# A change to a kernel

A Trainium2 kernel in raw Bass. Each change is traced through the code before it is run; then its result is given, and at the end why.

## The inputs

From the reference program:

~~~python
kernel_name = 'mk_early_fusion_d1_tok_img512_r4_a5b0e1'
~~~

The reference program's inputs, by name, type and shape:

~~~text
x: float32 [8, 32, 32, 29]
txt: float32 [8, 512, 128]
L0_tok_W: float32 [29, 128]
L0_attn_gamma: float32 [128]
L0_attn_beta: float32 [128]
L0_attn_Wq: float32 [128, 128]
L0_attn_bq: float32 [128]
L0_attn_Wk: float32 [128, 128]
L0_attn_bk: float32 [128]
L0_attn_Wv: float32 [128, 128]
L0_attn_bv: float32 [128]
L0_attn_Wpos: float32 [128, 128]
L0_attn_u_bias: float32 [8, 16]
L0_attn_v_bias: float32 [8, 16]
L0_attn_Wo: float32 [128, 128]
L0_attn_bo: float32 [128]
L0_ffn_Wr: float32 [128, 8]
L0_ffn_br: float32 [8]
L0_ffn_W1: float32 [8, 128, 512]
L0_ffn_W2: float32 [8, 128, 512]
L0_ffn_W3: float32 [8, 512, 128]
~~~

## The kernel

This version passes the check below. Parts that the changes do not touch are left out, as marked.

~~~python
from contextlib import ExitStack
import numpy as np
import concourse.bass as bass
from concourse import mybir
F32 = mybir.dt.float32
F16 = mybir.dt.float16
I32 = mybir.dt.int32
U32 = mybir.dt.uint32
ACT = mybir.ActivationFunctionType
ALU = mybir.AluOpType
AX = mybir.AxisListType
ds = bass.ds
P = 128
B = 8
S_IMG, S_TXT = 1024, 512
S = S_IMG + S_TXT
D = 128
NH, DH = 8, 16
UNITS = B * NH
F_IN = 29
NE = 8
HID = 512
CH = 512
NT = S // P
NC = S // CH
TC = CH // P
# ... lines 27 to 33 stand in the diff
QSCALE = float(1.0 / np.sqrt(np.float32(D)))
WSCALE = 64.0
# ... lines 36 to 42 stand in the diff
class Chain:
    def __init__(self, eng, sem, base=0):
        self.eng, self.sem, self.base, self.n = eng, sem, base, 0
    def add(self, ins):
        ins.then_inc(self.sem, 1)
        self.n += 1
    def settle(self):
        self.eng.wait_ge(self.sem, self.base + self.n)
    def settle_apart(self):
        self.settle()
        self.eng.sem_inc(self.sem, 1)
# ... lines 54 to 56 left out
def setup_block(nc, ctx, io, g):
    with ExitStack() as c:
        def sb(name, shape, dt=F32):
            return c.enter_context(nc.sbuf_tensor(name, shape, dt))
        def sem(name):
            return ctx.enter_context(nc.semaphore(name))
# ... lines 63 to 72 left out
        s_in, s_wt, s_rb, s_chain, s_wp, s_out, s_bd = (
            sem(n) for n in ("su_in", "su_wt", "su_rb", "su_chain", "su_wp", "su_out", "su_bd"))
        loads = [
# ... lines 76 to 82 left out
        with nc.Block() as block:
            @block.sync
            def _(sp):
# ... lines 86 to 88 left out
                for part, w in enumerate((wph, wpl, wph)):
                    rows = slice(part * DH, (part + 1) * DH)
                    sp.dma_start(io.WP3[0:NH, rows, :], w[:, :, :].rearrange("p a k -> p (a k)")).then_inc(s_out, 16)
                    sp.dma_start(io.WP3[NH, rows, :], w[0:DH, :, :].rearrange("p a k -> p (a k)")).then_inc(s_out, 16)
                sp.wait_ge(s_out, 16 * 6)
            @block.tensor
            def _(pe):
                pe.wait_ge(s_in, 16 * len(loads))
# ... lines 97 to 104 left out
            def _(dve):
                ch = Chain(dve, s_chain)
                dve.wait_ge(s_in, 16 * len(loads))
# ... lines 108 to 110 left out
                half = D // 2
# ... lines 112 to 120 left out
                dve.tensor_scalar(bd[:, :], hm[:, :], tmp[:, 2:3], None, ALU.mult).then_inc(s_bd, 1)
# ... lines 122 to 126 left out
def embed_block(nc, ctx, io, g):
    def kept(name, shape, dt=F32):
        return ctx.enter_context(nc.sbuf_tensor(name, shape, dt))
# ... lines 130 to 135 left out
    with ExitStack() as c:
        def sb(name, shape, dt=F32):
            return c.enter_context(nc.sbuf_tensor(name, shape, dt))
        def bank(name):
            return c.enter_context(nc.psum_tensor(name, [P, CH], F32))
        def sem(name):
            return ctx.enter_context(nc.semaphore(name))
# ... lines 143 to 167 left out
        s_out = [sem(f"em_out_stored{p}") for p in range(2)]
        links = 2 * (2 * NT + 3)
# ... lines 170 to 176 left out
        with nc.Block() as block:
            @block.sync
            def _(sp):
                def load(b):
                    sp.dma_start(x8[:, :, :], io.x[ds(b, 1)].rearrange("o a c f -> (o a c) f").rearrange(
                        "(t p) f -> p t f", p=P)).then_inc(s_x, 16)
                    sp.dma_start(h[:, 8:12, :], io.txt[ds(b, 1)].rearrange("o s d -> (o s) d").rearrange(
                        "(t p) d -> p t d", p=P)).then_inc(s_x, 16)
                def turn(b, p, nth, ahead, here):
# ... lines 186 to 193 left out
                    if here:
                        sp.wait_ge(s_lo, NC * (b + 2))
                        for t, parts in ((0, (hi[p], hi[p], lo[p])), (1, (hi[p], lo[p], hi[p]))):
                            dst = io.QK[ds(NH * b, NH), t, :, :]
                            for part, w in enumerate(parts):
                                sp.dma_start(dst[:, part * DH:(part + 1) * DH, :], w[:, t, :]).then_inc(s_out[p], 16)
                        sp.wait_ge(s_vs, NC * (b + 1) + 1)
                        sp.dma_start(io.VS[ds(NH * b, NH)].rearrange("h p n -> p h n"),
                                     vals[p][:, :, :, :].rearrange("p h t w -> p h (t w)")).then_inc(s_out[p], 16)
# ... lines 203 to 206 left out
                for p in range(2):
                    sp.sem_inc(s_out[p], 16 * 7)
                all_turns(sp, turn)
                for p in range(2):
                    sp.wait_ge(s_out[p], 16 * 7 * (B // 2 + 1))
            @block.gpsimd
            def _(pool):
# ... lines 214 to 229 left out
            def _(pe):
# ... lines 231 to 266 left out
            def _(act):
                act.sem_inc(s_full, 1)
                def turn(b, p, nth, ahead, here):
# ... lines 270 to 275 left out
                    if here:
                        for k in range(NC):
# ... lines 278 to 281 left out
                            act.activation(xn[:, cols], b_z[:, :], ACT.Identity, bias=g.beta[:, 0:1],
                                           scale=g.gamma[:, 0:1]).then_inc(s_xn, 1)
# ... lines 284 to 289 left out
                            for dst in (full, hi[p]):
                                act.activation(dst[:, 0, cols], b_q[:, :], ACT.Identity, bias=g.bqs[:, 0:1],
                                               scale=QSCALE)
# ... lines 293 to 296 left out
            def _(dve):
# ... lines 298 to 302 left out
                def turn(b, p, nth, ahead, here):
# ... lines 304 to 325 left out
                    dve.sem_inc(s_h0, 1)
                    for n, (src, dst) in enumerate(((h, z), (z, z2[1 - p]))):
# ... lines 328 to 343 left out
                        dve.sem_inc(s_z if n else s_hread, 1)
# ... lines 345 to 351 left out
    after = {"R": (5, 7, 9), "RC": (7, 9, 11), "X": (10, 12, 14, 16), "XC": (11, 13, 15, 17), "EV": (14, 26),
             "PV": (5, 9, 13, 17, 21, 25, 29), "NM": (32,), "GUARD": (34,)}
# ... lines 354 to 356 left out
        for _ in range(min(count, NT * NC - m)):
# ... lines 358 to 377 left out
LINKS_PREP = 2 * 4
def attend_block(nc, ctx, io, g):
    with ExitStack() as c:
        def sb(name, shape, dt=F32):
            return c.enter_context(nc.sbuf_tensor(name, shape, dt))
        def bank(name):
            return c.enter_context(nc.psum_tensor(name, [P, CH], F32))
        def sem(name):
            return ctx.enter_context(nc.semaphore("at_" + name))
        def pair(name, shape, dt=F32):
            return [sb(f"{name}{p}", shape, dt) for p in range(2)]
# ... lines 389 to 408 left out
        s_nm, s_guard, s_blank = sem("nm"), sem("guard"), sem("blank_rows")
        s_cxout, s_cxfree, s_apart = sem("cx_stored"), sem("cx_free"), sem("apart")
        s_sums, s_copied, s_cx, s_vchain, s_af, s_ah, s_dt, s_hi = (sem(n) for n in ("sums", "context_copied", "context", "vector_chain", "turned", "turned_hi", "diag", "diag_hi"))
        order = unit_order()
# ... lines 413 to 448 left out
        def turned(pe, k, p, use):
            pe.wait_ge(s_sread, use + 1)
# ... lines 451 to 454 left out
        def diagonal(pe, j, p, use):
            pe.wait_ge(s_sread, use + 1)
# ... lines 457 to 464 left out
        def premax(pe, m, p, v):
# ... lines 466 to 468 left out
            rows = slice(t * P, (t + 1) * P)
# ... lines 470 to 482 left out
            for i, (x, y, w, r, rows_out) in enumerate(pieces):
                ins = pe.matmul(out[0:rows_out, x - lo:y - lo], w, r, start=False, stop=(i == len(pieces) - 1))
            ins.then_inc(s_pre, 1)
        def turns(eng, body, batch_end):
            with eng.Fori(0, B) as b:
                with eng.Fori(0, NH // HEADS) as hp:
                    for n in range(HEADS):
                        p, head = n % 2, hp * HEADS + n
                        u = b * NH + head
                        body(p=p, u=u, q=1 - p, v=u + 1, loads=b * (NH // 2) + hp * (HEADS // 2) + n // 2 + 1 + p,
                             use=b * SHARED_B + hp * (HEADS * SHARED) + SHARED * (n + 1), head=head,
                             links=b * (NH * LINKS_PREP) + hp * (HEADS * LINKS_PREP) + LINKS_PREP * (n + 1))
                batch_end(b)
        with nc.Block() as block:
            @block.sync
            def _(sp):
                def load(q, v, head):
                    sp.dma_start(k3[q][0:PART, :], io.QK[ds(v, 1), 1].rearrange("o r s -> (o r) s")).then_inc(s_load[q], 16)
                    sp.dma_start(q3[q][0:PART, :], io.QK[ds(v, 1), 0].rearrange("o r s -> (o r) s")).then_inc(s_load[q], 16)
                    sp.dma_start(wp3[q][0:PART, :], io.WP3[ds(head, 1)].rearrange("o r s -> (o r) s")).then_inc(s_load[q], 16)
                    sp.dma_start(vo[q][:, :], io.VS[ds(v, 1)].rearrange("o r s -> (o r) s")).then_inc(s_load[q], 16)
                def guard(q, use):
                    sp.wait_ge(s_sread, use + SHARED + 1)
                    sp.dma_start(q3[q][GUARD_ROW:P, :], nmh[:, :]).then_inc(s_guard, 16)
                blank_rows = io.XS.rearrange("(u a r) d -> u a (r d)", u=UNITS, a=16)
                sp.wait_ge(s_clear, 2)
                load(0, 0, 0)
                sp.dma_start(io.QK[UNITS], io.QK[0]).then_inc(s_ahead, 16)
                sp.dma_start(io.VS[UNITS], io.VS[0]).then_inc(s_ahead, 16)
                guard(0, 0)
                sp.wait_ge(s_clear, 8)
                def body(p, u, q, v, loads, use, head, links):
                    sp.wait_ge(s_pv, u * GROUPS + 2)
                    load(q, v, head + 1)
                    guard(q, use)
                    sp.dma_start(blank_rows[ds(u, 1)].rearrange("o a n -> (o a) n"),
                                 io.blank[p].rearrange("(a r) d -> a (r d)", a=16)).then_inc(s_blank, 16)
                turns(sp, body, lambda b: sp.wait_ge(s_ahead, 32))
                sp.wait_ge(s_guard, 16 * (UNITS + 1))
                sp.wait_ge(s_blank, 16 * UNITS)
            @block.tensor
            def _(pe):
                pe.sem_inc(s_pv, 2)
                pe.wait_ge(g.s_tables, 16 * 5)
                def step(kind, n, p, u, q, v, loads, use):
# ... lines 528 to 531 left out
                    elif kind == "R":
                        if n == 0:
                            pe.wait_ge(s_load[q], loads * 64)
                        turned(pe, n, q, use + n)
                    elif kind == "X":
                        if n < NC:
                            pe.wait_ge(s_a, v * NC + n + 1)
                        diagonal(pe, n, q, use + 3 + n)
                    elif kind == "PRE":
                        if n % 9 == 0:
                            pe.wait_ge(s_dg, v * 4 + n // 9 + 1)
                        premax(pe, n, q, v)
                    elif kind == "GUARD":
                        pe.wait_ge(s_nm, v + 1)
                        pe.wait_ge(s_sread, use + 8)
                        pe.transpose(shared[0][0:NT, 0:P], nm[:, :], g.ident[:, :]).then_inc(s_shared, 1)
                for kind, n in PREPARE:
                    step(kind, n, None, None, 0, 0, 1, 0)
                def body(p, u, q, v, loads, use, head, links):
                    for kind, n in order:
                        step(kind, n, p, u, q, v, loads, use)
                def batch_end(b):
                    pe.wait_ge(s_evac, (b + 1) * (NH * NC) + 1)
                    pe.wait_ge(s_sread, b * SHARED_B + SHARED * (NH + 1) + 1)
                    for k in range(NC):
                        for what in (1, 0):
                            if k:
# ... lines 559 to 567 left out
            def _(act):
                act.sem_inc(s_exp, 3)
                act.sem_inc(s_cxfree, 1)
                act.wait_ge(s_clear, 8)
                def leading(kind, n, q, v):
                    if kind == "RC":
                        act.wait_ge(s_af, v * NC + n + 1)
                        act.activation(ah[q][:, n * CH + 1:(n + 1) * CH + 1], af[:, n, :], ACT.Identity).then_inc(s_ah, 1)
                    elif kind == "XC":
                        act.wait_ge(s_dt, v * 4 + n + 1)
                        act.activation(dgh[q][:, 3 * n:3 * n + 3, :], dt[:, n, :].rearrange("p (t x) -> p t x", t=3),
                                       ACT.Identity).then_inc(s_hi, 1)
                for kind, n in PREPARE:
                    leading(kind, n, 0, 0)
                def body(p, u, q, v, loads, use, head, links):
                    for kind, n in order:
                        leading(kind, n, q, v)
                        if kind == "S":
                            act.wait_ge(s_score, u * STEPS + n + 1)
                            if n % TC == 0:
                                act.wait_ge(s_pv, u * GROUPS + n // TC + 1)
                            act.activation(pt[:, (4 * ((GROUPS * p + n // TC) % 2)) + n % TC, :], score[n % 3][:, :],
                                           ACT.Exp).then_inc(s_exp, 1)
                def batch_end(b):
                    act.wait_ge(s_cxfree, b + 1)
                    for k in range(NC):
                        cols = slice(k * CH, (k + 1) * CH)
                        act.wait_ge(s_sums, b * NC + k + 1)
                        act.activation(sums[:, cols], shared[1][:, :], ACT.Identity).then_inc(s_copied, 1)
                        act.wait_ge(s_shared, b * SHARED_B + SHARED * (NH + 1) + k + 1)
                        act.activation(cx[:, cols], shared[0][:, :], ACT.Identity).then_inc(s_copied, 1)
                    act.wait_ge(s_copied, (b + 1) * (2 * NC))
                    act.sem_inc(s_sread, NC)
                turns(act, body, batch_end)
            @block.vector
            def _(dve):
# ... lines 604 to 614 left out
                dve.sem_inc(s_sread, 1)
                dve.sem_inc(s_max, 2)
                dve.sem_inc(s_evac, 1)
                dve.wait_ge(g.s_tables, 16 * 5)
                def step(ch, kind, n, p, u, q, v, use, head):
                    if kind == "R":
                        cols = slice(n * CH, (n + 1) * CH)
                        dve.wait_ge(s_shared, use + n + 1)
                        dve.scalar_tensor_tensor(ta[:, n, :], shared[0][:, :], g.rb[:, 0, head], rot[:, 0, cols],
                                                 ALU.add, ALU.mult)
                        dve.scalar_tensor_tensor(tb[:, n, :], shared[1][:, :], g.rb[:, 1, head], rot[:, 1, cols],
                                                 ALU.add, ALU.mult).then_inc(s_sread, 1)
                    elif kind == "X":
                        dve.wait_ge(s_shared, use + 3 + n + 1)
# ... lines 629 to 634 left out
                        dve.wait_ge(s_sread, use + 3 + n + 2)
                        dve.sem_inc(s_dt, 1)
# ... lines 637 to 643 left out
                    elif kind == "GUARD":
                        dve.wait_ge(s_shared, use + 8)
                        dve.tensor_copy(nmh[:, :], shared[0][0:NT, 0:P]).then_inc(s_sread, 1)
                    elif kind == "EV":
                        k = n
                        dve.wait_ge(s_pv, u * GROUPS + 3 * k + 3 + 2)
                        dve.tensor_copy(osb[:, ds(head[1], 1), k * CH:(k + 1) * CH].rearrange("p o s -> p (o s)"),
                                        o_bank[:, :]).then_inc(s_evac, 1)
                ch = Chain(dve, s_vchain)
                for kind, n in PREPARE:
                    step(ch, kind, n, None, None, 0, 0, 0, slice(0, 1))
                assert ch.n == LINKS_PREP
                def body(p, u, q, v, loads, use, head, links):
                    ch = Chain(dve, s_vchain, links)
                    for kind, n in order:
                        h = (None, head) if kind == "EV" else ds(head + 1, 1)
                        step(ch, kind, n, p, u, q, v, use, h)
                def batch_end(b):
                    for k in range(NC):
                        cols = slice(k * CH, (k + 1) * CH)
# ... lines 664 to 666 left out
                        dve.tensor_tensor(cx[:, cols], cx[:, cols], sums[:, cols], ALU.mult).then_inc(s_cx, 1)
                turns(dve, body, batch_end)
            @block.gpsimd
            def _(pool):
                def step(kind, n, q, v, use):
                    if kind == "R":
                        pool.wait_ge(s_sread, use + n + 2)
                        pool.tensor_tensor(af[:, n, :], ta[:, n, :], tb[:, n, :], ALU.add).then_inc(s_af, 1)
                    elif kind == "RC":
                        cols = slice(n * CH + 1, (n + 1) * CH + 1)
                        pool.wait_ge(s_ah, v * NC + n + 1)
                        pool.tensor_tensor(al[q][:, cols], af[:, n, :], ah[q][:, cols], ALU.subtract).then_inc(s_a, 1)
                    elif kind == "XC":
                        pool.wait_ge(s_hi, v * 4 + n + 1)
                        pool.tensor_tensor(dgl[q][:, 3 * n:3 * n + 3, :], dt[:, n, :].rearrange("p (t x) -> p t x", t=3),
                                           dgh[q][:, 3 * n:3 * n + 3, :], ALU.subtract).then_inc(s_dg, 1)
                pool.wait_ge(s_clear, 8)
                for kind, n in PREPARE:
                    step(kind, n, 0, 0, 0)
                def body(p, u, q, v, loads, use, head, links):
                    for kind, n in order:
                        step(kind, n, q, v, use)
                def batch_end(b):
                    pool.wait_ge(s_cx, (b + 1) * (2 * NC))
                    pool.sem_inc(s_apart, 1)
                    pool.dma_start(io.CT[ds(b, 1)].rearrange("o p s -> (o p) s"), cx[:, :]).then_inc(s_cxout, 16)
                    pool.wait_ge(s_cxout, 16 * (b + 1))
                    pool.sem_inc(s_cxfree, 1)
                turns(pool, body, batch_end)
                pool.wait_ge(s_apart, B)
def project_block(nc, ctx, io, g):
    with ExitStack() as c:
        def sb(name, shape, dt=F32):
            return c.enter_context(nc.sbuf_tensor(name, shape, dt))
        def bank(name):
            return c.enter_context(nc.psum_tensor(name, [P, CH], F32))
        def sem(name):
            return ctx.enter_context(nc.semaphore("pr_" + name))
# ... lines 705 to 714 left out
        s_const, s_o, s_hb, s_h1, s_var, s_std, s_xn, s_xt, s_xts, s_lg, s_lgr, s_chain = (
            sem(n) for n in ("const", "o_ready", "h_bias", "h1_done", "var", "std", "xn_done", "xt_ready",
                             "xt_copied", "logit_ready", "logit_read", "chain"))
        s_in, s_out = ([sem(f"{n}{k}") for k in range(NC)] for n in ("in", "stored"))
        links = 4
# ... lines 720 to 729 left out
        with nc.Block() as block:
            @block.sync
            def _(sp):
# ... lines 733 to 737 left out
                def load(b, k):
                    sp.dma_start(ct[k][:, :], contexts[ds(b, 1), k].rearrange("o p s -> (o p) s")).then_inc(s_in[k], 16)
                    sp.dma_start(h0[k][:, :, :], tokens[ds(b, 1), k].rearrange(
                        "o p t d -> (o p) t d")).then_inc(s_in[k], 16)
                def turn(r, k, nth, has):
                    if has(NC + 1) and has(1):
                        sp.wait_ge(s_h1, r + 2)
                        load(nth + 1 + (k == NC - 1), (k + 1) % NC)
                    if has(0):
                        sp.wait_ge(s_xn, r + 1)
                        sp.dma_start(io.H1[ds(r, 1)].rearrange("o p n -> (o p) n"),
                                     h1[k][:, :, :].rearrange("p t d -> p (t d)")).then_inc(s_out[k], 16)
                        sp.dma_start(io.XN[ds(r, 1)].rearrange("o p n -> (o p) n"),
                                     xn[k][:, :, :].rearrange("p t d -> p (t d)")).then_inc(s_out[k], 16)
                for k in range(NC):
                    sp.sem_inc(s_out[k], 32)
                    load(0, k)
                all_turns(sp, turn)
                for k in range(NC):
                    sp.wait_ge(s_out[k], 32 * (B + 1))
            @block.gpsimd
            def _(pool):
                pool.wait_ge(s_const, 48)
                with pool.Fori(0, B) as b:
                    for k in range(NC):
                        pool.wait_ge(s_in[k], 32 * (b + 1))
                        pool.tensor_tensor(h0[k][:, :, :], h0[k][:, :, :],
                                           bob[:, :].unsqueeze(1).to_broadcast([P, TC, D]), ALU.add).then_inc(s_hb, 1)
            @block.tensor
            def _(pe):
                pe.wait_ge(s_const, 48)
                def turn(r, k, nth, has):
                    before, ahead = (k - 1) % NC, (k + 2) % NC
                    if has(2):
                        pe.wait_ge(s_in[ahead], 32 * (nth + 1 + (k > 0)))
                        if has(-1):
                            pe.wait_ge(s_h1, r)
# ... lines 775 to 778 left out
                    if has(-1):
                        pe.wait_ge(s_xts, r)
# ... lines 781 to 785 left out
                    if has(0):
                        pe.wait_ge(s_xn, r + 1)
                        if has(-NC):
                            pe.wait_ge(s_xts, r - NC + 1)
                        for t in range(TC):
                            ins = pe.transpose(b_t[k][:, t * P:(t + 1) * P], xn[k][:, t, :], g.ident[:, :])
                        ins.then_inc(s_xt, 1)
                all_turns(pe, turn)
            @block.scalar
            def _(act):
                def turn(r, k, nth, has):
# ... lines 797 to 800 left out
                    if has(0):
                        act.wait_ge(s_xt, r + 1)
                        if has(-NC):
                            act.wait_ge(s_lg, r - NC + 1)
                        act.activation(xnt[k][:, :], b_t[k][:, :], ACT.Identity).then_inc(s_xts, 1)
                all_turns(act, turn)
            @block.vector
            def _(dve):
                dve.sem_inc(s_lgr, 1)
                dve.wait_ge(s_const, 48)
                def turn(r, k, nth, has):
# ... lines 812 to 816 left out
                    if has(1):
# ... lines 818 to 820 left out
                        dve.wait_ge(s_out[j], 32 * (nth + 1 + (k == NC - 1)))
                        dve.tensor_tensor(h1[j][:, :, :], b_o[j][:, :].rearrange("p (t d) -> p t d", t=TC),
                                          h0[j][:, :, :], ALU.add).then_inc(s_h1, 1)
                        dve.wait_ge(s_h1, r + 2)
# ... lines 825 to 832 left out
                    else:
                        dve.sem_inc(s_chain, 3)
# ... lines 835 to 842 left out
                    else:
                        dve.sem_inc(s_chain, 1)
# ... lines 845 to 853 left out
def route_block(nc, ctx, io, g):
    g.wh, g.wl = (ctx.enter_context(nc.sbuf_tensor(n, [P, 2, NE, HID], F16)) for n in ("w12_hi", "w12_lo"))
    g.w3 = ctx.enter_context(nc.sbuf_tensor("w3", [P, NE, TC, D], F32))
    g.s_w = ctx.enter_context(nc.semaphore("expert_weights"))
    with ExitStack() as c:
        def sb(name, shape, dt=F32):
            return c.enter_context(nc.sbuf_tensor(name, shape, dt))
        def sem(name):
            return ctx.enter_context(nc.semaphore("ro_" + name))
        w12 = sb("w12", [P, 2, NE, HID])
        s_w12, s_whi = sem("w12_in"), sem("w12_hi_done")
        rank, index, before = sb("rank", [P, NE]), sb("index", [P, SLOTS]), sb("before", [P, NE, NE])
        tri, ones, last = sb("tri", [P, P]), sb("ones", [P, P]), sb("last", [P, 1])
        l2, key, oh0, oh1 = (sb(n, [P, NG, NE]) for n in ("l2", "key", "oh0", "oh1"))
        sa, sbb = sb("scan_a", [P, NG, NE]), sb("scan_b", [P, NG, NE])
        v0, v1, r0, r1, gap, ex, den, s0, s1, e0, e1, imax, posf = (
            sb(n, [P, NG]) for n in ("v0", "v1", "r0", "r1", "gap", "ex", "den", "s0", "s1", "e0", "e1", "imax",
                                     "posf"))
        cnt = sb("cnt", [P, 2, NE])
        full = sb("fullm", [P, 2, NE])
# ... lines 874 to 880 stand in the diff
        token, meta = sb("token", [P, NG]), sb("meta", [P, NG, 2])
        rows, idx = [sb(f"rows{i}", [P, TC, ROW]) for i in range(RING)], [sb(f"idx{i}", [P, TC], I32) for i in range(RING)]
        bc, bp = (c.enter_context(nc.psum_tensor(n, [P, CH], F32)) for n in ("bc", "bp"))
        s_in, s_v, s_cnt, s_gap, s_ex, s_tp, s_pre, s_fix, s_fixed, s_pos = (
# ... lines 885 to 888 left out
        with nc.Block() as block:
            @block.sync
            def _(sp):
# ... lines 892 to 904 left out
                sp.dma_start(g.w3[:, :, :, :], io.W3.rearrange("e (c k) d -> k e c d", k=P)).then_inc(g.s_w, 16)
# ... lines 906 to 913 left out
            def _(act):
# ... lines 915 to 917 left out
                act.activation(g.wh[:, :, :, :], w12[:, :, :, :], ACT.Identity, scale=WSCALE).then_inc(s_whi, 1)
            @block.tensor
            def _(pe):
# ... lines 921 to 926 left out
                pe.matmul(bp[:, NE:2 * NE], ones[:, :], sa[:, NG - 1, :], start=True, stop=True).then_inc(s_pre, 1)
            @block.vector
            def _(dve):
                ch = Chain(dve, s_v)
                def do(ins):
                    ch.add(ins)
                    ch.settle()
# ... lines 934 to 985 left out
                while step < NG:
                    ch.add(dve.tensor_copy(dst[:, 0:step, :], src[:, 0:step, :]))
                    ch.add(dve.tensor_tensor(dst[:, step:NG, :], src[:, step:NG, :], src[:, 0:NG - step, :], ALU.add))
                    ch.settle()
                    src, dst, step = dst, (sa if dst is sbb else sbb), 2 * step
                assert src is sbb
                do(dve.tensor_copy(sa[:, :, :], sbb[:, :, :]))
# ... lines 993 to 1007 stand in the diff
                do(dve.tensor_reduce(posf[:, :], key[:, :, :], AX.X, ALU.add))
                do(dve.tensor_copy(g.pos[:, :], posf[:, :]))
                dve.sem_inc(s_pos, 1)
                do(dve.tensor_tensor(cmp_s[:, :, :], index[:, :].unsqueeze(2).to_broadcast([P, SLOTS, NE]),
                                     end[:, :].unsqueeze(1).to_broadcast([P, SLOTS, NE]), ALU.is_ge))
                do(dve.tensor_reduce(tef[:, :], cmp_s[:, :, :], AX.X, ALU.add))
                do(dve.tensor_scalar(tef[:, :], tef[:, :], float(NE - 1), None, ALU.min))
# ... lines 1015 to 1019 left out
            def _(pool):
                pool.wait_ge(s_pos, 1)
                with pool.Fori(0, NR // RING) as i:
                    for p in range(RING):
                        r = RING * i + p
                        pool.wait_ge(s_row[p], 32 * (i + 1))
                        pool.sem_inc(s_apart, 1)
                        pool.tensor_copy(idx[p][:, :], g.pos[:, ds(r * TC, TC)]).then_inc(s_idx, 1)
                        pool.tensor_copy(rows[p][:, :, 2 * D:ROW], meta[:, ds(r * TC, TC), :]).then_inc(s_idx, 1)
                        pool.wait_ge(s_idx, 2 * r + 2)
                        pool.sem_inc(s_apart, 1)
                        for t in range(TC):
                            pool.indirect_dma_start(io.XS, bass.IndirectOffsetOnAxis(idx[p][:, t:t + 1], 0),
                                                    rows[p][:, t, :], None).then_inc(s_sc[p], 16)
# ... lines 1034 to 1036 left out
def expert_block(nc, ctx, io, g):
    with ExitStack() as c:
        def sb(name, shape, dt=F32):
            return c.enter_context(nc.sbuf_tensor(name, shape, dt))
        def bank(name):
# ... lines 1042 to 1059 stand in the diff
        start = UNROLL
        loops = (SLOTS - start - UNROLL + 1) // UNROLL
        rest = start + UNROLL * loops
        def all_turns(eng, turn, experts=None):
            def several(s, count, turn_of):
# ... lines 1065 to 1071 left out
            several(1, start - 1, lambda n, e: fixed(1 + n, e))
            with eng.Fori(0, loops) as i:
                several(UNROLL * i + start, UNROLL, lambda n, e: turn(i, start + n, lambda k: True, e))
            several(rest, SLOTS - rest, lambda n, e: fixed(rest + n, e))
            fixed(SLOTS, experts(SLOTS - 1, 1) if experts else None)
# ... lines 1077 to 1086 stand in the diff
                    if has(UNROLL - 1):
                        if has(-1):
                            sp.wait_ge(s_place, s)
                        load(i, m + UNROLL - 1)
                for m in range(UNROLL - 2):
# ... lines 1092 to 1096 left out
                for b in range(B):
                    sp.dma_start(out[b * copies:(b + 1) * copies, :],
                                 io.OUT[b * copies:(b + 1) * copies, :]).then_inc(s_final, 16)
                sp.wait_ge(s_final, 16 * B + 1)
            @block.gpsimd
            def _(pool):
                def turn(i, m, has, e):
# ... lines 1104 to 1121 stand in the diff
                pe.wait_ge(g.s_w, 16)
# ... lines 1123 to 1151 stand in the diff
                    return [pe.snap(r, min_val=0, max_val=NE - 1) for r in registers[:count]]
                all_turns(pe, turn, experts)
            @block.scalar
            def _(act):
# ... lines 1156 to 1197 stand in the diff
    def dram(name, shape, dt=F32):
        return nc.dram_tensor(name, shape, dt, kind="Internal").ap()
    io.H0 = dram("h0_rows", (B, P, NT, D))
    io.QK = dram("qk_parts", (UNITS + 1, 2, PART, S), F16)
    io.VS = dram("v_rows", (UNITS + 1, P, NT * VW))
    io.WP3 = dram("wpos_parts", (NH + 1, PART, 2 * D), F16)
# ... lines 1204 to 1210 stand in the diff
            return ctx.enter_context(nc.sbuf_tensor(name, shape, dt))
        g = Names()
        g.ident, g.ident16 = sb("ident_sb", [P, P]), sb("ident16_sb", [P, P], F16)
        g.wt = sb("wt", [P, 4, D])
        g.bqs, g.bk, g.gamma, g.beta = (sb(n, [P, 1]) for n in ("bqs", "bk_sb", "gamma_sb", "beta_sb"))
        g.rb = sb("rb", [P, 2, NH + 1])
        g.lg = sb("logits", [P, NG, NE])
        g.pos = sb("pos", [P, NG], I32)
# ... lines 1219 to 1221 left out
def tables():
# ... lines 1223 to 1249 left out
    c = {
        "pe_tok": pe[:S_IMG],
        "tabs": np.stack(tabs),
        "rot": rot.astype(np.float32),
        "ident": np.eye(P, dtype=np.float32),
        "ident16": np.eye(P, dtype=np.float16),
        "mask1": np.repeat((row < col).astype(np.float32)[:, None], 3, 1),
        "mask2": np.repeat((row > col).astype(np.int32)[:, None], 3, 1),
        "head_mask": heads,
        "pick": pick,
        "token": (np.arange(NG)[None, :] * P + row).astype(np.float32),
        "blank": np.concatenate([np.zeros((2 * BLANK, ROW - 1), np.float32),
                                 (TOKENS + np.arange(2 * BLANK, dtype=np.float32))[:, None]], 1).reshape(2, BLANK, ROW),
        "last": last,
        "tri": (row < np.arange(P)[None, :]).astype(np.float32),
        "ones": np.ones((P, P), np.float32),
        "rank": np.broadcast_to(NE - np.arange(NE, dtype=np.float32), (P, NE)).copy(),
        "index": np.broadcast_to(np.arange(SLOTS, dtype=np.float32), (P, SLOTS)).copy(),
        "before": np.broadcast_to((np.arange(NE)[None, :] < np.arange(NE)[:, None]).astype(np.float32),
                                  (P, NE, NE)).copy(),
# ... lines 1270 to 1280 left out
    arrays, io = {}, Names()
# ... lines 1282 to 1285 left out
        vars(io)[name] = nc.dram_tensor(f"in_{name}", a.shape, mybir.dt.from_np(a.dtype), kind="ExternalInput").ap()
    io.out = nc.dram_tensor("out", (B, S, D), F32, kind="ExternalOutput").ap()
# ... lines 1288 to 1290 left out
~~~

## The check

Each version is built for the chip and then run in the instruction-level simulator with its race detector on. The run must end, and the outputs must be finite and agree with the reference within bounds. A version can fail by a data race, a semaphore race, a deadlock, NaN or inf, wrong values, a read of memory that it has not written, or a refusal by the build. The simulator fills memory that was never written with NaN and refuses most reads of bytes that still belong to an earlier tile. The race detector takes semaphore waits and drains, with what follows from them, as order. Queue order serves between TensorE's matmuls and transposes, except in the row-tile case below; on another engine it does not order a compute instruction's write after an earlier compute instruction's read, whatever the distance. It also counts as data races, when nothing orders them, two engines on one PSUM bank and 32-partition quadrant, reads included; two matmuls from different row tiles of one tiling mode into one bank and quadrant; and two Pool instructions in which different Q7 cores both read or both write the same 16 partitions, the cores being counted from each operand's start partition. A wait on an engine's compute instruction covers its earlier compute instructions. Most reads of SBUF or PSUM bytes last written under another tensor's name are refused, padding included.

## Change 1, to the kernel above

~~~diff
--- before.py
+++ after.py
@@ -27,7 +27,9 @@
 NG = B * NT
 NR = B * NC
 TOKENS = B * S
-SLOTS = NG + NE
+SW = 2
+WIDE = SW * P
+SLOTS = NG // SW + NE
 PART = 3 * DH
 GUARD_ROW = P - 1
 EPS = 1e-5
@@ -36,7 +38,7 @@
 HEADS = 4
 UNROLL = 8
 ROW = 2 * D + 2
-BLANK = SLOTS * P // UNITS
+BLANK = SLOTS * WIDE // UNITS
 RING = 4
 VW = 2 * DH
 DW = P + 1
@@ -874,7 +876,7 @@
         drop, kept = sb("drop", [P, 2]), sb("kept", [P, 2])
         dsel = sb("dsel", [P, 2, NE])
         tot, nt, start, end, base = (sb(n, [P, NE]) for n in ("tot", "ntile", "start", "end", "base"))
-        cmp_t, cmp_s, bsel = sb("cmp_t", [P, NE, NG]), sb("cmp_s", [P, SLOTS, NE]), sb("bsel", [P, NE, NE])
+        cmp_t, cmp_s, bsel = sb("cmp_t", [P, NE, NG // SW]), sb("cmp_s", [P, SLOTS, NE]), sb("bsel", [P, NE, NE])
         tef = sb("tef", [P, SLOTS])
         cxl = sb("cxl", [P, 2])
         h1l, xnl = sb("h1l", [P, D]), sb("xnl", [P, D])
@@ -993,15 +995,15 @@
                 dve.sem_inc(s_tp, 1)
                 dve.wait_ge(s_pre, 2)
                 do(dve.tensor_copy(tot[:, :], bp[:, NE:2 * NE]))
-                do(dve.tensor_scalar(posf[:, :], index[:, 0:NG], float(P), None, ALU.mult))
-                do(dve.tensor_tensor(cmp_t[:, :, :], tot[:, :].unsqueeze(2).to_broadcast([P, NE, NG]),
-                                     posf[:, :].unsqueeze(1).to_broadcast([P, NE, NG]), ALU.is_gt))
+                do(dve.tensor_scalar(posf[:, 0:NG // SW], index[:, 0:NG // SW], float(WIDE), None, ALU.mult))
+                do(dve.tensor_tensor(cmp_t[:, :, :], tot[:, :].unsqueeze(2).to_broadcast([P, NE, NG // SW]),
+                                     posf[:, 0:NG // SW].unsqueeze(1).to_broadcast([P, NE, NG // SW]), ALU.is_gt))
                 do(dve.tensor_reduce(nt[:, :], cmp_t[:, :, :], AX.X, ALU.add))
                 do(dve.tensor_tensor(bsel[:, :, :], before[:, :, :], nt[:, :].unsqueeze(1).to_broadcast([P, NE, NE]),
                                      ALU.mult))
                 do(dve.tensor_reduce(start[:, :], bsel[:, :, :], AX.X, ALU.add))
                 do(dve.tensor_tensor(end[:, :], start[:, :], nt[:, :], ALU.add))
-                do(dve.tensor_scalar(base[:, :], start[:, :], float(P), -1.0, ALU.mult, ALU.add))
+                do(dve.tensor_scalar(base[:, :], start[:, :], float(WIDE), -1.0, ALU.mult, ALU.add))
                 do(dve.tensor_tensor(base[:, :], bp[:, 0:NE], base[:, :], ALU.add))
                 do(dve.tensor_tensor(key[:, :, :], sa[:, :, :], over_g(base[:, :]), ALU.add))
                 do(dve.tensor_tensor(key[:, :, :], key[:, :, :], oh0[:, :, :], ALU.mult))
@@ -1042,18 +1044,19 @@
             return c.enter_context(nc.psum_tensor(name, [P, CH], F32))
         def sem(name):
             return ctx.enter_context(nc.semaphore("ex_" + name))
-        rows = [sb(f"ex_rows{i}", [P, ROW]) for i in range(UNROLL)]
-        xth, xtl = ([sb(f"ex_{n}{i}", [P, P], F16) for i in range(2)] for n in ("xth", "xtl"))
-        h1s, pr, gl = ([sb(f"ex_{n}{i}", [P, HID]) for i in range(2)] for n in ("h1s", "pr", "gl"))
-        y = [sb(f"ex_y{i}", [P, D]) for i in range(2)]
-        place = [sb(f"ex_place{i}", [P, 1], I32) for i in range(2)]
-        b_x, b_y = bank("b_x"), bank("b_y")
+        rows = [sb(f"ex_rows{i}", [P, SW, ROW]) for i in range(UNROLL)]
+        xth, xtl = ([sb(f"ex_{n}{i}", [P, WIDE], F16) for i in range(2)] for n in ("xth", "xtl"))
+        h1s, pr = ([sb(f"ex_{n}{i}", [P, CH]) for i in range(2)] for n in ("h1s", "pr"))
+        gl = [[sb(f"ex_gl{i}_{j}", [P, CH]) for j in range(2)] for i in range(2)]
+        y = [sb(f"ex_y{i}", [P, SW, D]) for i in range(2)]
+        place = [sb(f"ex_place{i}", [P, SW], I32) for i in range(2)]
+        b_x, b_y = bank("b_x"), [bank(f"b_y{i}") for i in range(2)]
         b1, b2 = ([bank(f"{n}{i}") for i in range(2)] for n in ("b1_", "b2_"))
         s_xt, s_xth, s_xts, s_h, s_h1, s_pr, s_gl, s_y, s_ys, s_place, s_apart, s_final = (
             sem(n) for n in ("xt_ready", "xt_hi", "xt_lo", "h_ready", "h1_copied", "product", "gelu", "y_ready",
                              "y_done", "place", "apart", "final"))
         s_x, s_out = [sem(f"rows{i}_in") for i in range(UNROLL)], [sem("y0_stored"), sem("y1_stored")]
-        def half(i, m):
+        def pair(i, m):
             return m % 2, UNROLL // 2 * i + m // 2
         def quarter(i, m):
             return m % UNROLL, i + m // UNROLL
@@ -1077,10 +1080,10 @@
         with nc.Block() as block:
             @block.sync
             def _(sp):
-                xs = io.XS.rearrange("(s p) d -> s p d", p=P)
+                xs = io.XS.rearrange("(s t p) d -> s p t d", t=SW, p=P)
                 def load(i, m):
                     n, _ = quarter(i, m)
-                    sp.dma_start(rows[n][:, :], xs[ds(UNROLL * i + m, 1)].rearrange("o p d -> (o p) d")).then_inc(
+                    sp.dma_start(rows[n][:, :, :], xs[ds(UNROLL * i + m, 1)].rearrange("o p t d -> (o p) t d")).then_inc(
                         s_x[n], 16)
                 def turn(i, m, has, e):
                     s = UNROLL * i + m
@@ -1104,18 +1107,19 @@
                     s = UNROLL * i + m
                     if has(-1):
                         n, _ = quarter(i, m - 1)
-                        p, _ = half(i, m - 1)
-                        pool.wait_ge(s_ys, s + 1)
+                        p, _ = pair(i, m - 1)
+                        pool.wait_ge(s_ys, s + 2)
                         pool.sem_inc(s_apart, 1)
-                        pool.tensor_copy(place[p][:, :], rows[n][:, 2 * D + 1:ROW]).then_inc(s_place, 1)
+                        pool.tensor_copy(place[p][:, :], rows[n][:, :, 2 * D + 1]).then_inc(s_place, 1)
                         pool.wait_ge(s_place, s)
                         pool.sem_inc(s_apart, 1)
-                        pool.indirect_dma_start(io.OUT, bass.IndirectOffsetOnAxis(place[p][:, 0:1], 0),
-                                                y[p][:, :], None).then_inc(s_out[p], 16)
+                        for t in range(SW):
+                            pool.indirect_dma_start(io.OUT, bass.IndirectOffsetOnAxis(place[p][:, t:t + 1], 0),
+                                                    y[p][:, t, :], None).then_inc(s_out[p], 16)
                 all_turns(pool, turn)
                 pool.wait_ge(s_apart, 2 * SLOTS)
                 for p in range(2):
-                    pool.wait_ge(s_out[p], 16 * (SLOTS // 2))
+                    pool.wait_ge(s_out[p], 16 * SW * (SLOTS // 2))
                 pool.sem_inc(s_final, 1)
             @block.tensor
             def _(pe):
@@ -1123,29 +1127,40 @@
                 def turn(i, m, has, e):
                     s = UNROLL * i + m
                     p = m % 2
-                    if has(1):
-                        n, before = quarter(i, m + 1)
-                        pe.wait_ge(s_x[n], 16 * (before + 1))
-                        pe.wait_ge(s_xts, s + 2)
-                        pe.transpose(b_x[:, 0:P], rows[n][:, 0:D], g.ident[:, :]).then_inc(s_xt, 1)
-                    if has(0):
-                        pe.wait_ge(s_xts, s + 2)
-                        pe.wait_ge(s_pr, s + 1)
-                        for j, out in enumerate((b1[p], b2[p])):
-                            for q in range(TC):
-                                for n, (w, x) in enumerate(((g.wh, xth), (g.wh, xtl), (g.wl, xth))):
-                                    ins = pe.matmul(out[:, q * P:(q + 1) * P],
-                                                    w[:, j, ds(e[1], 1), q * P:(q + 1) * P].rearrange("p o h -> p (o h)"),
-                                                    x[p][:, :], start=(n == 0), stop=(n == 2))
-                        ins.then_inc(s_h, 1)
-                    if has(-1):
-                        pe.wait_ge(s_gl, s)
-                        pe.wait_ge(s_ys, s)
-                        for q in range(TC):
-                            ins = pe.matmul(b_y[:, 0:D], gl[1 - p][:, q * P:(q + 1) * P],
-                                            g.w3[:, ds(e[0], 1), q, :].rearrange("p o d -> p (o d)"), start=(q == 0),
-                                            stop=(q == TC - 1))
-                        ins.then_inc(s_y, 1)
+                    for half in range(2):
+                        if has(0):
+                            if half == 0:
+                                pe.wait_ge(s_xts, s + 2)
+                            pe.wait_ge(s_pr, 2 * s + half + 1)
+                            for j, out in enumerate((b1[half], b2[half])):
+                                for c in range(2):
+                                    q = 2 * half + c
+                                    for n, (w, x) in enumerate(((g.wh, xth), (g.wh, xtl), (g.wl, xth))):
+                                        ins = pe.matmul(
+                                            out[:, c * WIDE:(c + 1) * WIDE],
+                                            w[:, j, ds(e[1], 1), q * P:(q + 1) * P].rearrange("p o h -> p (o h)"),
+                                            x[p][:, :], start=(n == 0), stop=(n == 2))
+                            ins.then_inc(s_h, 1)
+                        if has(1) and half == 0:
+                            n, before = quarter(i, m + 1)
+                            pe.wait_ge(s_x[n], 16 * (before + 1))
+                            pe.wait_ge(s_xts, s + 2)
+                            for t in range(SW):
+                                ins = pe.transpose(b_x[:, t * P:(t + 1) * P], rows[n][:, t, 0:D], g.ident[:, :])
+                            ins.then_inc(s_xt, 1)
+                        if has(-1):
+                            pe.wait_ge(s_gl, 2 * s - 1 + half)
+                            if half == 0:
+                                pe.wait_ge(s_ys, s)
+                            for c in range(2):
+                                q = 2 * half + c
+                                for t in range(SW):
+                                    ins = pe.matmul(b_y[1 - p][:, t * D:(t + 1) * D],
+                                                    gl[1 - p][half][:, c * WIDE + t * P:c * WIDE + (t + 1) * P],
+                                                    g.w3[:, ds(e[0], 1), q, :].rearrange("p o d -> p (o d)"),
+                                                    start=(q == 0 and t == 0), stop=(q == TC - 1 and t == SW - 1))
+                            if half == 1:
+                                ins.then_inc(s_y, 1)
                 registers = [pe.alloc_register(f"expert{n}") for n in range(2 * UNROLL + 1)]
                 def experts(s, count):
                     pe.load(registers[:count], g.te[0:1, ds(s, count)])
@@ -1156,42 +1171,54 @@
                 def turn(i, m, has, e):
                     s = UNROLL * i + m
                     p = m % 2
+                    if has(0):
+                        act.wait_ge(s_h, 2 * s + 1)
+                        act.activation(h1s[0][:, :], b1[0][:, :], ACT.Identity, scale=WSCALE ** -2).then_inc(s_h1, 1)
                     if has(1):
                         act.wait_ge(s_xt, s + 2)
-                        if has(-1):
-                            act.wait_ge(s_h, s)
-                        act.activation(xth[1 - p][:, :], b_x[:, 0:P], ACT.Identity).then_inc(s_xth, 1)
-                    if has(-1):
-                        act.wait_ge(s_pr, s + 2)
-                        act.activation(gl[1 - p][:, :], pr[1 - p][:, :], ACT.Gelu).then_inc(s_gl, 1)
+                        act.activation(xth[1 - p][:, :], b_x[:, 0:WIDE], ACT.Identity).then_inc(s_xth, 1)
                     if has(0):
-                        act.wait_ge(s_h, s + 1)
-                        act.activation(h1s[p][:, :], b1[p][:, :], ACT.Identity,
-                                       scale=WSCALE ** -2).then_inc(s_h1, 1)
+                        act.wait_ge(s_pr, 2 * s + 3)
+                        if has(-2):
+                            act.wait_ge(s_y, s - 1)
+                        act.activation(gl[p][0][:, :], pr[0][:, :], ACT.Gelu).then_inc(s_gl, 1)
+                        act.wait_ge(s_h, 2 * s + 2)
+                        act.activation(h1s[1][:, :], b1[1][:, :], ACT.Identity, scale=WSCALE ** -2).then_inc(s_h1, 1)
+                        act.wait_ge(s_pr, 2 * s + 4)
+                        act.activation(gl[p][1][:, :], pr[1][:, :], ACT.Gelu).then_inc(s_gl, 1)
                 all_turns(act, turn)
             @block.vector
             def _(dve):
                 dve.sem_inc(s_pr, 2)
-                dve.sem_inc(s_ys, 1)
+                dve.sem_inc(s_ys, 2)
                 dve.sem_inc(s_xts, 1)
                 def turn(i, m, has, e):
                     s = UNROLL * i + m
                     p = m % 2
+                    def product(half):
+                        dve.wait_ge(s_h1, 2 * s + half + 1)
+                        if has(-1):
+                            dve.wait_ge(s_gl, 2 * s - 1 + half)
+                        dve.tensor_tensor(pr[half][:, :], b2[half][:, :], h1s[half][:, :], ALU.mult).then_inc(s_pr, 1)
+                    if has(0):
+                        product(0)
                     if has(1):
                         dve.wait_ge(s_xth, s + 2)
-                        dve.tensor_tensor(xtl[1 - p][:, :], b_x[:, 0:P], xth[1 - p][:, :],
+                        dve.tensor_tensor(xtl[1 - p][:, :], b_x[:, 0:WIDE], xth[1 - p][:, :],
                                           ALU.subtract).then_inc(s_xts, 1)
                     if has(0):
-                        dve.wait_ge(s_h1, s + 1)
-                        dve.tensor_tensor(pr[p][:, :], b2[p][:, :], h1s[p][:, :], ALU.mult).then_inc(s_pr, 1)
+                        product(1)
                     if has(-1):
                         n, _ = quarter(i, m - 1)
-                        _, before = half(i, m - 1)
+                        _, before = pair(i, m - 1)
                         dve.wait_ge(s_y, s)
                         if m > 2:
-                            dve.wait_ge(s_out[1 - p], 16 * before)
-                        dve.scalar_tensor_tensor(y[1 - p][:, :], b_y[:, 0:D], rows[n][:, 2 * D:2 * D + 1],
-                                                 rows[n][:, D:2 * D], ALU.mult, ALU.add).then_inc(s_ys, 1)
+                            dve.wait_ge(s_out[1 - p], 16 * SW * before)
+                        for t in range(SW):
+                            ins = dve.scalar_tensor_tensor(y[1 - p][:, t, :], b_y[1 - p][:, t * D:(t + 1) * D],
+                                                           rows[n][:, t, 2 * D:2 * D + 1], rows[n][:, t, D:2 * D],
+                                                           ALU.mult, ALU.add)
+                        ins.then_inc(s_ys, 1)
                 all_turns(dve, turn)
 STAGES = (setup_block, embed_block, attend_block, project_block, route_block, expert_block)
 def program(nc, io):
@@ -1204,7 +1231,7 @@
     io.CT = dram("context", (B, P, S))
     io.H1 = dram("residual", (NR, P, TC * D))
     io.XN = dram("normed_rows", (NR, P, TC * D))
-    io.XS = dram("routed_rows", (SLOTS * P, ROW))
+    io.XS = dram("routed_rows", (SLOTS * WIDE, ROW))
     io.OUT = dram("final_rows", (TOKENS + 2 * BLANK, D))
     with ExitStack() as ctx:
         def sb(name, shape, dt=F32):
~~~

### Trace

1. The diff in order.
 - Constants: SW = 2, WIDE = 256, SLOTS 96 + 8 = 104 becomes 48 + 8 = 56. BLANK goes from 104·128/64 = 208 to 56·256/64 = 224.
 - Route: `cmp_t` narrows to 48, and `posf`, `index` and `base` use WIDE.
 - Expert buffers: `rows`, `xth`, `xtl`, `y` and `place` are doubled. `h1s`, `pr` and `b1`/`b2` are now indexed by half, `gl` by parity and half, and `b_y` is two banks.
 - SP: one load of 256 rows per slot.
 - Pool: two indirect stores per slot, with waits on `s_ys` and `s_out`.
 - PE, Activation, Vector: two halves per slot, with new counts on `s_h`, `s_h1`, `s_pr`, `s_gl`, `s_ys`, `s_out`.
 - DRAM: XS has 56·256 = 14336 rows, and OUT has TOKENS + 448 rows.

2. Shapes. `blank_rows` needs 14336 = 64·16·14, and `io.blank[p]` has 224 = 16·14 rows, so both sides match. The constant `blank` follows BLANK. `index[:, 0:48]` fits width 56. The tile count per expert is the number of k < 48 with 256k < tot, which is the ceiling. `base` = 256·start − 1 keeps the old form. The routed rows total 12288, and the sum of ceilings is at most 55, below 56.

3. Loop bounds. start = 8, loops = (56−8−8+1)//8 = 5, rest = 48, leaving 8 fixed turns and the closing one. The old values 11, 96 and 8 had the same form. This closes.

4. PE against Vector on `b1`/`b2`. PE waits `s_pr >= 2*s + half + 1`. The start value is 2, and product (s−1, half) brings it to 2 + 2(s−1) + half + 1 = 2s + half + 1. At s = 0 it needs 1 and 2, which the seed gives. That product waited on `s_h1`, so the Activation read of `b1[half]` is covered too.

5. `xth`/`xtl`. The wait `s_h >= s` before the write of `xth[1 - p]` is gone. Does anything still protect slot s−1's operands? Activation first runs `act.wait_ge(s_h, 2 * s + 1)`, which covers all of slot s−1's matmuls on the earlier PE stream. Vector's `xtl` write follows `s_xth`. PE rewrites `b_x` after `s_xts >= s+2`, reached by slot s's `xtl` from seed 1. Both close.

6. `h1s`, `pr`, `gl`. Activation waited for `s_pr` of (s−1, half) before its previous Gelu, so `h1s[half]` is free. Vector waits `s_gl >= 2s−1+half`, exactly the Gelu of (s−1, half), before overwriting `pr[half]`. `gl[p]` was last read by slot s−2's output product; `s_y >= s−1` counts it. Its second half follows on the same Activation stream after that wait.

7. Is there a cycle? For a middle trip s = 10, PE issues half 0 after `s_xts` 12 and `s_pr` 21, both from turn 9. Activation copies on `s_h` 21, and Vector's product needs `s_gl` 19, from turn 9. The transpose of slot 11 follows half 0. Activation reads it after its first copy, and Vector subtracts after its product. PE's half 1 needs `s_pr` 22, also from turn 9. No wait points forward.

8. PSUM. Banks are 1 + 2 + 2 + 2 = 7 of 8. Within `b1[half]`, c = 0 finishes before c = 1 clears the bits; its data stay, as the Trainium skill's PSUM page says only bits are cleared. In `b_y`, start is set only for q = 0, t = 0. Then t = 1 finds clear bits and overwrites, the page's first idiom with disjoint columns. `pe.wait_ge(s_ys, s)` means seed 2 plus slots through s−3, the last reader of that bank. Each output is 256 fp32 or less, inside a bank.

9. `y` and `place`. Pool waits `s_ys >= s+2`, which is slot s−1 finished with seed 2. Vector, before writing `y[1-p]` for slot s−1, waits `s_out >= 32*before`. For slot 2 (m = 3) before = 1, so 32 covers slot 0's two stores. `place[p]` is free by the same chain. The final count is 16·2·28 per parity. `place[p]` and `rows[n][:, :, 2*D+1]` are both [128, 2]. `rows[n]` reloads follow `s_place`, which follows `s_ys`. These close.

10. Are the destinations of the stores disjoint while unordered? Blank rows carry index TOKENS + (0..447): unit u of XS receives `blank[u % 2]`, 224 rows. XS row r therefore carries TOKENS + (r mod 448) when it stays blank. Within one store of 128 rows the indices are unique.

11. Between slots, the only completion waits are Vector's on the same parity. Before slot s+1's store, only slot s−1's and older stores must be complete. Slot s's stores may be in flight with slot s+1's. Together they name 512 consecutive XS rows, against a period of 448. Row 256s + j (j < 64) and row 256s + 448 + j carry the same index: the first is slot s, t = 0, partitions 0–63; the second is slot s+1, t = 1, partitions 64–127. In the old code the two slots named 256 rows against a period of 416, and the nearest repeat was three slots away, already ordered by the parity wait.

12. Do both stay blank? Rows of an expert fill from the start of its tiles, so slot s must be wholly unused. Used slots number 48 plus a share lost to rounding. With at most eight fractional remainders this is around 52 and never above 55. With 54 or fewer used, at least two unused slots end the list. If slots 54 and 55 are unused, rows 13824 + j and 14272 + j both have index TOKENS + 384 + j, j < 64, since 13824 mod 448 = 384. The two stores write the same OUT rows.

13. Does some other line order them? Pool's wait for slot 55's output is `s_ys`, and Vector's wait before it is on `s_out[1]`, for slot 53. `s_place` and `s_apart` are raised without regard to store completion. Both stores are issued by Pool, but the Trainium skill's DMA page says two DMAs through one queue are not ordered in their writes; only the completion semaphore orders them. The pair is unordered. These OUT rows are never copied to `out`, so values are unharmed.

14. Space. The expert phase grows by roughly 20 KiB over a modest base with 48 KiB of weights; no limit is near.

15. Weighing. The engine handshakes and routing arithmetic close. The remaining fault is the blank rows' shared OUT destinations between consecutive unused slots. It depends on at least two unused slots, which is very likely, and on the detector following the real indices of an indirect store. The former stores into OUT were likewise unordered but disjoint, which fits a detector that does so. The forecast is a data race in DRAM near the end of the expert loop, with a pass possible if such stores are not compared.

Verdict before the run: it fails with a data race (chance of passing: 39 in 100).

### Result

The version failed with a data race.

~~~text
RaceCondition: Single-core race (core 0)
WRITE(final_rows) without proper synchronization with prior op WRITE(final_rows) that updates ex_y1_stored to 816, but this WRITE only waited on ex_y1_stored >= 800. Both are SDMA packets (numbered per (queue, engine) ring, over the whole run, in the order their producers registered them): prior is packet #211 on SWDGE queue 0 (qPoolDynamic) engine 0; current is packet #214 on SWDGE queue 0 (qPoolDynamic) engine 8: different SDMA engines of one queue, and nothing but a waited semaphore orders packets across engines. Remedy: wait the earlier DMA's semaphore before issuing the later one, or keep [cut]
Prior Instruction I-8881 :  PL DMACopy out=[dt.float32@final_rows_set:[[128, 12736], [1, 128]]] in=[dt.float32@ex_y1_set:[[256, 128], [1, 128]], dt.int32@ex_place1_set:[[2, 128], [1, 1]], R[Pool_last_index_8879]] queue=qPoolDynamic mode=Copy oob_is_err=True cce_op=AluOpType.bypass single_packet=False ant_dge_precooked=False  update:S[ex_y1_stored]+=16
Current Instruction I-8895 :  PL DMACopy out=[dt.float32@final_rows_set:[[128, 12736], [1, 128]]] in=[dt.float32@ex_y0_set+128:[[256, 128], [1, 128]], dt.int32@ex_place0_set+1:[[2, 128], [1, 1]], R[Pool_last_index_8893]] queue=qPoolDynamic mode=Copy oob_is_err=True cce_op=AluOpType.bypass single_packet=False ant_dge_precooked=False  update:S[ex_y0_stored]+=16
~~~

## Trying a fix

Step 11 found it: `ex_y1_stored` 816 is slot 51's `t = 0` store, while `ex_y0_set+128` is slot 52's `t = 1`; both name TOKENS + 64..127. The wait reached only 800. Pool must await the preceding slot's stores; same-slot stores are disjoint.

~~~diff
--- before.py
+++ after.py
@@ -1112,4 +1112,7 @@
                         pool.sem_inc(s_apart, 1)
                         pool.tensor_copy(place[p][:, :], rows[n][:, :, 2 * D + 1]).then_inc(s_place, 1)
+                        if has(-2):
+                            q, done = pair(i, m - 2)
+                            pool.wait_ge(s_out[q], 16 * SW * (done + 1))
                         pool.wait_ge(s_place, s)
                         pool.sem_inc(s_apart, 1)
~~~

For slot 52 the new wait asks `ex_y1_stored` for 32 * 26 = 832, both stores of slot 51. Older slots follow through Pool's earlier waits, and 256 rows within a slot stay below the period of 448. Every counted increment comes from a store already issued, so no cycle arises. The risk is a different fault in the last slots or in the final copy that this stop hid; the closed handshakes make a pass likely. Chance of passing: 90 in 100.

The patched version passed the check.

The run confirms that ordering slot s's stores after slot s-1's cures the fault for the check; the patched version was not run on a chip. "Pool must await" is too strict: more patterns of `BLANK` dump rows than the two in `"blank"`, chosen by unit in place of `io.blank[p]`, with `io.OUT` longer to match, would part the destinations too. A larger `BLANK` alone would not do, since 64 units of `BLANK` rows have to fill XS exactly. The wait orders more than needed, since routed rows have disjoint destinations, and gives up the overlap of adjacent slots' stores.

## Why change 1 failed

The deciding rule, from the Trainium skill's DMA page, is that sharing a queue does not order the writes of two stores; a wait on the first one's completion semaphore before the second is issued does. Before the change the parity waits were enough: adjacent slots named 256 rows against a period of 416, and a repeat lay at least three slots away. A chip's result would likely be unharmed (not run): both stores write zeros into the rows that they share, which lie past TOKENS, and `out` has only TOKENS rows.

On a chip. Only the checker objects to this; by the code and the pages no harm to the result on a chip follows (not run).

The trace in hindsight. Steps 10, 11 and 13 decided it and hold. Step 14 is false: "grows by roughly 20 KiB" should be 14408 bytes: rows 8256, `xth`/`xtl` 1024, `gl` 4096, `y` 1024, `place` 8. Step 12 is too strict in saying that slot s must be wholly unused: a slot that holds fewer than 64 routed rows still has blank rows below row 64, and slot s+1 needs only a matching blank row from row 192 on. The result settles one doubt, that the detector follows the real indices of an indirect store. It also shows blank rows in both slots of the reported pair, but not how many slots are wholly unused. The patched version keeps the same half-slot handshakes, which supports steps 4 to 9 in the simulator.

To carry over. When a slot that scatters padding rows to dump rows grows, recount the repeat period of the dump indices against all rows in stores that can be in flight together, here two adjacent slots ordered only by parity.
